# A change to a kernel

A Trainium2 kernel in raw Bass. Each change is traced through the code before it is run; then its result is given, and at the end why.

## The inputs

From the reference program:

~~~python
kernel_name = 'mk_decoder_postln_d1_seqx_r4_be45d5'
~~~

The reference program's inputs, by name, type and shape:

~~~text
x: float32 [16, 256, 256]
ctx_1024: float32 [16, 256, 256]
mask_BxS2_bk0: bool [16, 256]
L0_attn_W_in: float32 [2064, 256]
L0_attn_b_in: float32 [2064]
L0_attn_in_ln_w: float32 [256]
L0_attn_in_ln_b: float32 [256]
L0_attn_W_out: float32 [256, 512]
L0_attn_out_ln_w: float32 [256]
L0_attn_out_ln_b: float32 [256]
L0_attn_smear_factor: float32 [16]
L0_attn_log_scale: float32 [16]
L0_xattn_g1: float32 [256]
L0_xattn_b1: float32 [256]
L0_xattn_g2: float32 [256]
L0_xattn_b2: float32 [256]
L0_xattn_Wq: float32 [256, 1024]
L0_xattn_Wkv: float32 [256, 2048]
L0_xattn_Wout: float32 [1024, 256]
L0_ffn_Wr: float32 [256, 8]
L0_ffn_br: float32 [8]
L0_ffn_W1: float32 [8, 256, 1024]
L0_ffn_b1: float32 [8, 1024]
L0_ffn_W2: float32 [8, 1024, 256]
L0_ffn_b2: float32 [8, 256]
~~~

## The kernel

This version passes the check below. Parts that the changes do not touch are left out, as marked.

~~~python
from contextlib import ExitStack
import numpy as np
import concourse.bass as bass
from concourse import mybir
F32 = mybir.dt.float32
F32R = mybir.dt.float32r
U8 = mybir.dt.uint8
I32 = mybir.dt.int32
U32 = mybir.dt.uint32
ALU = mybir.AluOpType
ACT = mybir.ActivationFunctionType
AX_X = mybir.AxisListType.X
P = 128
B, S, D = 16, 256, 256
TC = S // P
KC = D // P
# ... lines 17 to 32 left out
E, F, TOP = 8, 1024, 2
T = B * S
FC = F // P
SLOTS = 256
N_TILES = (T * TOP + E * (SLOTS - 1)) // SLOTS
REGION = T
SPARE = E * REGION
JUNK = SPARE + (N_TILES + 1) * SLOTS
LIST = JUNK + E * REGION + S
SC = SLOTS // P
MAX_TILES = REGION // SLOTS
RING = 3
ROUNDS = N_TILES // RING
assert N_TILES % RING == 0
class Signal:
    def __init__(self, sem, per, start=None):
        self.sem, self.per = sem, per
        self.start = per if start is None else start
    def at(self, b, n):
        return b * self.per + (self.start + n)
def decoder_layer(nc, x, ctx_in, mask, w_in_t, w_out_t, wq, wkv, wout, cols, rows, heads_rows, y_bias, wr,
# ... lines 54 to 58 left out
    with stack:
        def sem(name):
            return stack.enter_context(nc.semaphore(name))
        def sig(name, per, start=None):
            return Signal(sem(name), per, start)
# ... lines 64 to 69 left out
        with ExitStack() as inner:
            def half(name, shape):
# ... lines 72 to 85 left out
def self_phase(nc, sem, sig, x, w_in_t, w_out_t, wq, wkv, wout, wr, cols, rows, heads_rows, y_bias, x1_dram, list_dram,
# ... lines 87 to 90 left out
    PROB_RING, PT_RING = 6, 4
    with ExitStack() as stack:
        def sb(name, shape, dt=F32):
            return stack.enter_context(nc.sbuf_tensor(name, shape, dt))
# ... lines 95 to 190 left out
        def _(sp):
            def rows_of(nb):
                return x[nb].rearrange("(c p) d -> p c d", p=P)
            def pass_wait(s, value):
                sp.wait_ge(s.sem, value)
                sp.sem_inc(passed["sp"], 1)
# ... lines 197 to 226 left out
            sp.dma_start(list_dram[0:JUNK, :].rearrange("(p n) a -> p (n a)", p=P), zero_list[:]).then_inc(list_zeroed, 16)
# ... lines 228 to 236 left out
            with sp.Fori(0, B) as b:
                pass_wait(zx_ready, zx_ready.at(b, 1))
                sp.dma_start(x_raw[:], rows_of((b + 2) % B)).then_inc(x_loaded.sem, 16)
                pass_wait(x_res_ready, x_res_ready.at(b, 1))
                sp.dma_start(x_again[:], rows_of(b)).then_inc(again_loaded.sem, 16)
                spread_early(b)
                pass_wait(x1_ready, x1_ready.at(b, 1))
# ... lines 244 to 251 left out
            for g in range(HPC):
                sp.wait_ge(parts_loaded[g].sem, parts_loaded[g].at(B - 1, parts_loaded[g].per))
        @block.gpsimd
        def _(pool):
# ... lines 256 to 278 left out
            def low_q(b):
                for n in range(2):
# ... lines 281 to 283 left out
                    pool.tensor_tensor(q_lo[:, m, :], q_t[:, m, :], q_hi[:, m, :].bitcast(F32), ALU.subtract).then_inc(q_split.sem, 1)
            def low_k(b):
                for n in range(2):
                    m = slice(2 * n, 2 * n + 2)
                    pool.wait_ge(k_hi_ready.sem, k_hi_ready.at(b, n + 1))
                    pool.tensor_tensor(k_lo[:, m, :], k_t[:, m, :], k_hi[:, m, :].bitcast(F32), ALU.subtract).then_inc(k_split.sem, 1)
# ... lines 290 to 313 left out
        def _(act):
# ... lines 315 to 322 left out
            for k in range(KC):
                nc.scalar.copy(win_hi[:, k, :], win_s[:, k, :]).then_inc(consts_a, 1)
# ... lines 325 to 329 left out
            def exps(b, u):
                act.wait_ge(score_taken.sem, score_taken.at(b, u + 1))
                slot = prob[:, u % PROB_RING, :]
# ... lines 333 to 336 left out
            def take_transposed(b, u):
                act.wait_ge(pt_filled.sem, pt_filled.at(b, u + 1))
                act.wait_ge(av_done.sem, av_done.at(b, u - PT_RING + 1))
                nc.scalar.copy(pt[:, u % PT_RING, :], ptb[u % 2][:, 0:3 * P]).then_inc(pt_taken[u % 2].sem, 1)
            def take_xt(b):
# ... lines 342 to 347 left out
                nc.scalar.copy(xn_hi[:], xn_t[:]).then_inc(xn_hi_ready.sem, 1)
            def take_y(b):
                filled(b, YP)
                taken(nc.scalar.activation(gate_tanh[:], proj[YP % 2][0:HEADS, 0:S], ACT.Tanh, bias=half_by[:, 0:1], scale=0.5), YP)
            def take_q(b, n):
                f = QP + n
                if n == 0:
                    act.wait_ge(q_split.sem, q_split.at(b - 1, 2))
                    for g in range(HPC):
                        act.wait_ge(parts_loaded[g].sem, parts_loaded[g].at(b - 1, parts_loaded[g].per))
# ... lines 358 to 372 left out
            def high_k(b, n):
                f = KP + n
                act.wait_ge(proj_taken[f % 2].sem, proj_taken[f % 2].at(b, f // 2 + 1))
                nc.scalar.copy(k_hi[:, 2 * n:2 * n + 2, :], k_t[:, 2 * n:2 * n + 2, :]).then_inc(k_hi_ready.sem, 1)
# ... lines 377 to 391 left out
                def part(b):
                    filled(b, WO + c)
                    act.wait_ge(out_used.sem, out_used.at(b - 1, 1))
                    taken(nc.scalar.copy(out_s[:, c, :], proj[(WO + c) % 2][:, 0:D]), WO + c)
# ... lines 396 to 406 left out
            for s in (exp_ready, *pt_taken):
                act.sem_inc(s.sem, s.per)
# ... lines 409 to 425 left out
        def _(dve):
# ... lines 427 to 450 left out
            for k in range(KC):
                dve.wait_ge(consts_a, 2 + k + 1)
                dve.tensor_tensor(win_lo[:, k, :], win_s[:, k, :], win_hi[:, k, :].bitcast(F32), ALU.subtract).then_inc(consts_v, 1)
# ... lines 454 to 456 left out
            for s in (residual_ready, x1_ready, x1_stored, out_used, score_taken, rden_ready, prob_ready):
                dve.sem_inc(s.sem, s.per)
# ... lines 459 to 476 left out
            def low_x(b):
                dve.wait_ge(xn_hi_ready.sem, xn_hi_ready.at(b, 1))
                dve.tensor_tensor(xn_lo[:], xn_t[:], xn_hi[:].bitcast(F32), ALU.subtract).then_inc(xn_split.sem, 1)
            def forget_gates(b):
# ... lines 481 to 485 left out
                for g in range(HPC):
                    dve.wait_ge(parts_loaded[g].sem, parts_loaded[g].at(b - 1, parts_loaded[g].per))
                dve.tensor_copy(pos_parts[0:HEADS, :], pos[:]).then_inc(pos_steps.sem, 1)
                dve.wait_ge(pos_steps.sem, pos_steps.at(b, 3))
                dve.tensor_tensor(pos_parts[32:32 + HEADS, :], pos[:], pos_parts[0:HEADS, :].bitcast(F32),
                                  ALU.subtract).then_inc(pos_steps.sem, 1)
# ... lines 492 to 523 left out
            def masked_scores(b, u):
                apart(pt_filled, pt_filled.at(b, u - PROB_RING + 1))
                apart(score_filled, score_filled.at(b, u + 1))
                slot, bank = prob[:, u % PROB_RING, :], score[u % 2]
# ... lines 528 to 534 left out
            def probabilities(b, u):
                dve.wait_ge(rden_ready.sem, rden_ready.at(b, u + 1))
                slot = prob[:, u % PROB_RING, :]
# ... lines 538 to 594 left out
        def _(pe):
# ... lines 596 to 643 left out
            def scores(b, u):
                g, m = divmod(u, EC)
                pe.wait_ge(score_taken.sem, score_taken.at(b, u - 1))
                if m == 0:
                    pe.wait_ge(parts_loaded[g].sem, parts_loaded[g].at(b - 1, parts_loaded[g].per))
# ... lines 649 to 672 left out
                def part(b):
                    pe.wait_ge(gated.sem, gated.at(b, 2))
                    bk_ = free(b, WO + c)
                    full(project(bk_[:, 0:D], lambda k: gated_t[:, k, c * P:(c + 1) * P], lambda k: wo[:, k, :], EC))
# ... lines 677 to 718 left out
def cross_phase(nc, sem, sig, ctx_in, mask, x1_dram, x2_dram, list_dram, ident, vx, pt, wq_s, wkv_s, wox, wr_s, col, row,
# ... lines 720 to 728 left out
    PROB_RING = 6
    QUADS = HEADS // 4
    with ExitStack() as stack:
        def sb(name, shape, dt=F32):
            return stack.enter_context(nc.sbuf_tensor("x_" + name, shape, dt))
        def bank(name):
            return stack.enter_context(nc.psum_tensor("x_" + name, [P, 512], F32))
        def signal(name, per, start=None):
# ... lines 737 to 739 left out
        before = sb("before", [P, P])
# ... lines 741 to 840 left out
        def _(sp):
            x1_rows, x2_rows = (a.rearrange("(b c p) d -> b p c d", c=TC, p=P) for a in (x1_dram, x2_dram))
            def pass_wait(s, value):
                sp.wait_ge(s.sem, value)
                sp.sem_inc(passed["sp"], 1)
# ... lines 846 to 855 left out
            with sp.Fori(0, B) as b:
                pass_wait(mask_ready, mask_ready.at(b - 1, 1))
                sp.dma_start(mask_raw[:], mask[(b + 1) % B].broadcast_to([P, S // 4])).then_inc(mask_loaded.sem, 16)
                pass_wait(zlat_ready, zlat_ready.at(b, 1))
                sp.dma_start(x1_raw[:], x1_rows[(b + 3) % (B + 1)]).then_inc(x1_loaded.sem, 16)
                pass_wait(zctx_ready, zctx_ready.at(b, 1))
                sp.dma_start(ctx_raw[:], context_of((b + 2) % B)).then_inc(ctx_loaded.sem, 16)
                pass_wait(x2_ready, x2_ready.at(b, 1))
# ... lines 864 to 872 left out
        def _(pool):
# ... lines 874 to 877 left out
            pool.iota(expert_i[:], pattern=[[1, E]], base=0, channel_multiplier=0).then_inc(consts, 1)
            pool.iota(token_i[:], pattern=[[P, TC]], base=-S, channel_multiplier=1).then_inc(consts, 1)
# ... lines 880 to 891 left out
            def low_keys(b):
                for n in range(2):
                    keys = slice(n * S, (n + 1) * S)
                    pool.wait_ge(keys_hi_ready.sem, keys_hi_ready.at(b, n + 1))
                    pool.tensor_tensor(keys_lo[:, :, keys], keys_t[n], keys_hi[:, :, keys].bitcast(F32),
                                       ALU.subtract).then_inc(keys_split.sem, 1)
# ... lines 898 to 901 left out
            def low_part(b, n):
                pool.wait_ge(high_ready.sem, high_ready.at(b, n + 1))
                lows_over(b, n)
                pool.tensor_tensor(part_of(n, q_lo, k_lo), whole_of(n), part_of(n, q_hi, k_hi).bitcast(F32),
                                   ALU.subtract).then_inc(low_ready.sem, 1)
            def scatter(b):
# ... lines 908 to 920 left out
                pool.wait_ge(scattered.sem, scattered.at(b, scattered.per))
                pool.sem_inc(scatter_over.sem, 1)
            for s in (scatter_over, token_steps):
                pool.sem_inc(s.sem, s.per)
# ... lines 925 to 948 left out
        def _(act):
# ... lines 950 to 953 left out
            def exps(b, u):
                act.wait_ge(score_taken.sem, score_taken.at(b, u + 1))
                slot = prob[:, u % PROB_RING, :]
                nc.scalar.activation(slot, slot, ACT.Exp, bias=low[:, u:u + 1], scale=-1.0,
                                     accum_out=den[:, u:u + 1]).then_inc(exp_ready.sem, 1)
            def take_transposed(b, u):
                act.wait_ge(pt_filled.sem, pt_filled.at(b, u + 1))
                act.wait_ge(av_done.sem, av_done.at(b, u // 4 - 1))
                nc.scalar.copy(pt[:, u % PX_RING, :], ptb[u % 2][:, :]).then_inc(pt_taken[u % 2].sem, 1)
            def take_values(b, m):
# ... lines 964 to 966 left out
                nc.scalar.copy(ox_t[:, m, :], av[m % 2][:, 0:S]).then_inc(av_taken[m % 2].sem, 1)
# ... lines 968 to 973 left out
            def take_keys_t(b, f, w, bias, n):
# ... lines 975 to 981 left out
                nc.scalar.copy(keys_hi[:, :, keys], keys_t[n]).then_inc(keys_hi_ready.sem, 1)
# ... lines 983 to 986 left out
            def high_part(b, n):
# ... lines 988 to 991 left out
                nc.scalar.copy(part_of(n, q_hi, k_hi), whole_of(n)).then_inc(high_ready.sem, 1)
# ... lines 993 to 997 left out
            def part(n):
                return lambda b: high_part(b, n)
            def v_part(fills, n, half):
                return lambda b: take_v(b, fills[n], n, half)
            for s in (exp_ready, margin_tanh_ready, *pt_taken, *av_taken):
                act.sem_inc(s.sem, s.per)
            act.wait_ge(consts, N_CONSTS)
            for hi, w in weights:
                nc.scalar.copy(hi, w).then_inc(weights_hi, 1)
# ... lines 1007 to 1034 left out
        def _(dve):
# ... lines 1036 to 1043 left out
            dve.memset(junk_off[:], float(JUNK)).then_inc(consts_v, 1)
# ... lines 1045 to 1047 left out
            dve.tensor_scalar(next_free[:], expert_no[:], float(REGION), float(JUNK), ALU.mult, ALU.add).then_inc(consts_v, 1)
# ... lines 1049 to 1051 left out
            for s in (residual_ready, x2_ready, x2_stored, score_taken, prob_ready, rden_ready, route_steps, margin_steps,
                      margin_ready, either_ready, slot_ready):
                dve.sem_inc(s.sem, s.per)
# ... lines 1055 to 1069 left out
            def input_normalised(b):
                for ln, n, z, raw, ready in ((LN_LAT, 1, zlat, x1_raw, zlat_ready), (LN_CTX, 0, zctx, ctx_raw, zctx_ready)):
                    dve.wait_ge(rstd_ready[ln].sem, rstd_ready[ln].at(b, NTH[ln]))
                    if not isinstance(b, int):
# ... lines 1074 to 1091 left out
            def take_part(b, n):
                f = KQ[n]
                if not (isinstance(b, int) and n < WHOLES):
# ... lines 1095 to 1097 left out
            def take_v(b, f, n, half):
                filled(b, f)
                last = (b, XC // 2) if half == 0 else (b - 1, XC)
                dve.wait_ge(av_done.sem, av_done.at(*last))
                taken(dve.tensor_copy(vx[:, n, 512 * half:512 * (half + 1)], proj[f % 2][:, :]), f)
            def spread_mask(b):
                dve.wait_ge(mask_loaded.sem, mask_loaded.at(b, 16))
                dve.wait_ge(score_taken.sem, score_taken.at(b, UNITS))
                dve.tensor_scalar(mask_add[:, 0:S], mask_raw[:].bitcast(U8), 1.0, -MASKED, ALU.subtract, ALU.mult).then_inc(mask_ready.sem, 1)
# ... lines 1107 to 1116 left out
            def probabilities(b, h):
                dve.wait_ge(rden_ready.sem, rden_ready.at(b, h + 1))
                for u in (2 * h, 2 * h + 1):
                    slot = prob[:, u % PROB_RING, :]
                    ins = dve.tensor_scalar(slot, slot, rden[:, u:u + 1], None, ALU.mult)
                ins.then_inc(prob_ready.sem, 1)
            def best_two(b):
# ... lines 1124 to 1147 left out
                dve.tensor_tensor(margin[:], best[:, :, 0], best[:, :, 1], ALU.subtract).then_inc(margin_ready.sem, 1)
                dve.tensor_tensor(either[:], chosen[:, :, 0, :], chosen[:, :, 1, :], ALU.add).then_inc(either_ready.sem, 1)
            def list_places(b):
# ... lines 1151 to 1162 left out
                dve.tensor_scalar(next_free[:], next_free[:], junk_off[:, 0:1], None, ALU.subtract)
# ... lines 1164 to 1170 left out
            def part(n):
                return lambda b: take_part(b, n)
            def v_part(fills, n, half):
                return lambda b: take_v(b, fills[n], n, half)
# ... lines 1175 to 1179 left out
            for n, ((hi, w), lo) in enumerate(zip(weights, weights_lo)):
                dve.wait_ge(weights_hi, n + 1)
                dve.tensor_tensor(lo, w, hi.bitcast(F32), ALU.subtract).then_inc(weights_split, 1)
# ... lines 1183 to 1191 left out
            with dve.Fori(0, B) as b:
# ... lines 1193 to 1206 left out
            dve.tensor_tensor(counts[:], next_free[:], expert_base[:], ALU.subtract).then_inc(counts_ready, 1)
        @block.tensor
        def _(pe):
# ... lines 1210 to 1251 left out
            def keys_of(b, f, n):
                if f == 0:
                    pe.wait_ge(keys_split.sem, keys_split.at(b, n + 1))
                chunk_pair(b, KQ[3 * f + n], (wkv_hi, wkv_lo), 2 * f * P, slice(n * S, (n + 1) * S))
            def queries(b, f):
                chunk_pair(b, KQ[3 * f + 2], (wq_hi, wq_lo), 2 * f * P, slice(S, N_KEYS))
            def values_of(b, fills, n, half):
                bk_ = free(b, fills[n])
                cols = slice(INNER + 512 * half, INNER + 512 * (half + 1))
# ... lines 1261 to 1284 left out
            def scores(b, i):
# ... lines 1286 to 1290 left out
                tokens = slice(c * P, (c + 1) * P)
                for a, z in ((0, 0), (1, 0), (0, 1)):
                    for o in range(2):
                        rows = slice(DH_X * o, DH_X * (o + 1))
# ... lines 1295 to 1325 left out
            def v_parts(fills, half):
                return [lambda b, n=n: values_of(b, fills, n, half) for n in range(NC)]
# ... lines 1328 to 1332 left out
            first, second = v_parts(V0, 0), v_parts(V1, 1)
# ... lines 1334 to 1337 left out
            for f in range(LT + 1, FILLS):
                if f in KQ:
                    kq[KQ.index(f)](-1)
                elif f in V0:
                    first[V0.index(f)](-1)
# ... lines 1343 to 1347 left out
            before_ = {1: second[1], 2: second[2], 4: last_values_and_context, 5: latents_transposed, 6: x2_transposed,
                       8: kq[1], 9: kq[2], 10: kq[3], 11: kq[4], 12: kq[6], 13: kq[7], 14: kq[8], 15: kq[9], 16: kq[10],
                       17: kq[11], 18: first[3]}
            after_ = {0: second[0], 1: output, 6: kq[0], 7: logits, 9: prefixes, 11: kq[5], 13: first[0], 15: first[1],
                      17: first[2]}
            scores(0, 0)
            with pe.Fori(0, B) as b:
# ... lines 1355 to 1370 left out
                    rest[f](B)
                else:
                    skip(B, f)
# ... lines 1374 to 1379 stand in the diff
        def bank(name):
            return stack.enter_context(nc.psum_tensor(name, [P, 512], F32))
        def sig(name, per, start=None):
            return Signal(sem(name), per, RING * per if start is None else start)
        tile_i = sb("tile_i", [P, N_TILES], I32)
        tile_no = sb("tile_no", [P, N_TILES])
# ... lines 1386 to 1391 left out
        is_past = sb("is_past", [P, N_TILES, E])
        past_tiles = sb("past_tiles", [P, N_TILES, E])
        expert_f = sb("expert_f", [P, N_TILES])
        first_f = sb("first_f", [P, N_TILES])
        expert_rows_f = sb("expert_rows_f", [P, N_TILES])
        tile_base = sb("tile_base", [P, N_TILES], I32)
        tile_expert = sb("tile_expert", [P, N_TILES], I32)
# ... lines 1399 to 1406 left out
        w1_half, w2_half = ([slice(n * size // HALVES, (n + 1) * size // HALVES) for n in range(HALVES)] for size in (KC, FC))
        w1_s = sb("w1_s", [P, KC, F])
        w2_s = sb("w2_s", [P, FC, D])
        w1_lo = [sb(f"w1_lo{i}", [P, KC, F], F32R) for i in range(RING)]
        w2_lo = [sb(f"w2_lo{i}", [P, FC, D], F32R) for i in range(RING)]
        b1_s = [sb(f"b1_s{i}", [P, FC]) for i in range(RING)]
        b2_s = [sb(f"b2_s{i}", [P, D]) for i in range(RING)]
        w1_hi = [sb(f"w1_hi{i}", [P, KC, F], F32R) for i in range(RING)]
        w2_hi = [sb(f"w2_hi{i}", [P, FC, D], F32R) for i in range(RING)]
        tokens = [sb(f"tokens{i}", [P, SC], I32) for i in range(RING)]
# ... lines 1417 to 1425 stand in the diff
        xb = [sb(f"xb{q}", [P, TC, D]) for q in range(2)]
        half_sum = sb("half_sum", [P, TC, D])
        res3 = sb("res3", [P, TC, D])
# ... lines 1429 to 1434 left out
        h_bank = [bank(f"h_bank{i}") for i in range(FC // 2)]
# ... lines 1436 to 1439 left out
        w1_loaded = [sig(f"w1_loaded{n}", 16, 0) for n in range(HALVES)]
        w2_loaded = [sig(f"w2_loaded{n}", 16, 0) for n in range(HALVES)]
        b1_loaded = [sig(f"b1_loaded{i}", 16, 0) for i in range(RING)]
        b2_loaded = [sig(f"b2_loaded{i}", 16, 0) for i in range(RING)]
        tokens_loaded = [sig(f"tokens_loaded{i}", 16, 0) for i in range(RING)]
        gathered = [sig(f"gathered{i}", 16 * SC, 0) for i in range(RING)]
        y_stored = [Signal(sem(f"y_stored{i}"), 16, 16) for i in range(RING)]
        xt_filled, xt_taken = sig("xt_filled", 1), sig("xt_taken", 1)
        h_filled, h_taken = sig("h_filled", FC // 2), sig("h_taken", FC // 2)
        y_filled, y_taken = sig("y_filled", 1), sig("y_taken", 1)
        xg_hi_ready, w1_hi_ready, w2_hi_ready = sig("xg_hi_ready", 1, 0), sig("w1_hi_ready", HALVES, 0), sig("w2_hi_ready", HALVES, 0)
        w1_split, w2_split = sig("w1_split", HALVES, 0), sig("w2_split", HALVES, 0)
        h_hi_ready, h_split = sig("h_hi_ready", FC // 2, 0), sig("h_split", FC // 2, 0)
# ... lines 1453 to 1455 left out
        out_stored = [Signal(sem(f"out_stored{q}"), 16, 16) for q in range(2)]
        sum_steps = Signal(sem("sum_steps"), 3, 6)
        stats3 = Signal(sem("stats3"), 1, 2)
# ... lines 1459 to 1464 stand in the diff
            def pass_wait(s, value):
# ... lines 1466 to 1514 stand in the diff
                if not isinstance(r, int):
                    pass_wait(sum_steps, sum_steps.at(b - 2, 2))
                sp.dma_start(xb[q][:], x2_rows[b + 1]).then_inc(xb_loaded[q].sem, 16)
            def store_out(r, q):
                b = 2 * r + q
                pass_wait(ob_ready, ob_ready.at(b, 1))
# ... lines 1521 to 1523 left out
            with sp.Fori(1, B // 2) as r:
# ... lines 1525 to 1532 left out
        def _(pool):
            pool.iota(tile_i[:], pattern=[[1, N_TILES]], base=0, channel_multiplier=0).then_inc(consts, 1)
            pool.iota(bound_i[:], pattern=[[SLOTS, MAX_TILES]], base=0, channel_multiplier=0).then_inc(consts, 1)
            pool.memset(half_e[:], -0.5).then_inc(consts, 1)
            pool.iota(region_i[:], pattern=[[REGION, E]], base=0, channel_multiplier=0).then_inc(consts, 1)
            pool.wait_ge(consts, 4)
            pool.tensor_copy(region[:], region_i[:]).then_inc(consts, 1)
            pool.tensor_copy(tile_no[:], tile_i[:]).then_inc(consts, 1)
# ... lines 1541 to 1573 stand in the diff
                b = 2 * r + q
                pool.wait_ge(slots_ready.sem, slots_ready.at(b, 1))
                pool.sem_inc(passed["pool"], 1)
                pool.wait_ge(sum_steps.sem, sum_steps.at(b - 2, 2))
                pool.sem_inc(passed["pool"], 1)
                for c in range(TC):
                    for j in range(TOP):
                        pool.indirect_dma_start(yb[q][:, c, j, :], None, y_dram, bass.IndirectOffsetOnAxis(
# ... lines 1582 to 1589 left out
            with pool.Fori(0, B // 2 - 1) as r:
# ... lines 1591 to 1594 left out
            rows(B // 2 - 1, 1)
            reciprocal_root(B - 2)
            reciprocal_root(B - 1)
# ... lines 1598 to 1643 stand in the diff
                dve.wait_ge(s.sem, value)
                dve.sem_inc(passed["dve"], 1)
            def step(ins, n):
# ... lines 1647 to 1654 left out
            step(dve.tensor_tensor(is_past[:], tile_no[:].unsqueeze(2).broadcast_to([P, N_TILES, E]),
                                   last_tile[:].unsqueeze(1).broadcast_to([P, N_TILES, E]), ALU.is_ge), 4)
            step(dve.tensor_tensor(past_tiles[:], is_past[:], tiles_of[:].unsqueeze(1).broadcast_to([P, N_TILES, E]),
# ... lines 1658 to 1661 left out
            step(dve.tensor_tensor(first_f[:], tile_no[:], first_f[:], ALU.subtract), 8)
            dve.tensor_scalar(tile_expert[:], expert_f[:], float(E - 1), None, ALU.min)
            step(dve.scalar_tensor_tensor(out=expert_rows_f[:], in0=first_f[:], scalar=float(SLOTS), in1=expert_rows_f[:],
                                          op0=ALU.mult, op1=ALU.add), 9)
            dve.tensor_copy(tile_base[:], expert_rows_f[:]).then_inc(plan, 1)
            own = slots[:, 1:B + 1, :, :].rearrange("p b c j -> p (b c j)")
            dve.memset(closing[:, 0:1], 0.0)
            dve.tensor_scalar(closing[:, 1:E], tiles_of[:, 0:E - 1], float(SLOTS), float(REGION), ALU.mult, ALU.subtract)
            step(dve.tensor_tensor(in_region[:], own.unsqueeze(2).broadcast_to([P, B * TC * TOP, E]),
                                   region[:].unsqueeze(1).broadcast_to([P, B * TC * TOP, E]), ALU.is_ge), 11)
            step(dve.tensor_tensor(gaps[:], in_region[:], closing[:].unsqueeze(1).broadcast_to([P, B * TC * TOP, E]),
                                   ALU.mult), 12)
            step(dve.tensor_reduce(gap[:], gaps[:], AX_X, ALU.add), 13)
# ... lines 1675 to 1731 stand in the diff
                                row_no[:, bass.ds(b, 1), :, :].rearrange("p o c j -> p (o c) j")).then_inc(slots_ready.sem, 1)
            def combine(r, q, last=False):
                b = 2 * r + q
                g = gates[:, b + 1, :, :] if isinstance(b, int) else gates[:, bass.ds(b + 1, 1), :, :].rearrange("p o c j -> p (o c) j")
                dve.wait_ge(xb_loaded[q].sem, xb_loaded[q].at(r, 16))
                dve.wait_ge(rows_back[q].sem, rows_back[q].at(r, rows_back[q].per))
# ... lines 1738 to 1758 left out
                for c in range(TC):
                    ins = dve.tensor_scalar(ob[q][:, c, :], res3[:, c, :], mv3[:, c, 0:1], rstd3[:, c:c + 1],
                                            ALU.subtract, ALU.mult)
# ... lines 1762 to 1764 left out
            with dve.Fori(0, B // 2 - 1) as r:
# ... lines 1766 to 1768 left out
                combine(B // 2 - 1, q, last=True)
        @block.tensor
        def _(pe):
# ... lines 1772 to 1780 stand in the diff
                        ins = transpose(xt_bank[:, k * SLOTS + c * P:k * SLOTS + (c + 1) * P],
# ... lines 1782 to 1789 stand in the diff
                for m in range(FC // 2):
                    pe.wait_ge(h_taken.sem, h_taken.at(t - 1, m + 1))
                    for n in range(2):
                        f = 2 * m + n
                        for k in range(KC):
                            for a, z in part_pairs:
# ... lines 1796 to 1804 stand in the diff
                    for f in range(FC):
                        if c == 0 and f % 2 == 0:
                            pe.wait_ge(h_split.sem, h_split.at(t, f // 2 + 1))
                        for a, z in part_pairs:
# ... lines 1809 to 1825 stand in the diff
    def a(name):
        return np.asarray(inputs[name])
    def by_partition(v):
# ... lines 1829 to 1832 left out
    arrays = {
# ... lines 1834 to 1851 left out
        "b1": a("L0_ffn_b1").reshape(E, FC, P).transpose(0, 2, 1),
# ... lines 1853 to 1862 left out
~~~

## The check

Each version is built for the chip and then run in the instruction-level simulator with its race detector on. The run must end, and the outputs must be finite and agree with the reference within bounds. A version can fail by a data race, a semaphore race, a deadlock, NaN or inf, wrong values, a read of memory that it has not written, or a refusal by the build. The simulator fills memory that was never written with NaN and refuses most reads of bytes that still belong to an earlier tile.

## Change 1, to the kernel above

~~~diff
--- before.py
+++ after.py
@@ -1374,6 +1374,9 @@
 def expert_phase(nc, sem, w1, b1, w2, b2, x2_dram, list_dram, out, ident, gates, slots, counts):
     y_dram = nc.dram_tensor("expert_rows", (N_TILES * SLOTS, D), F32).ap()
     HALVES = 2
+    H_RING = 2
+    AHEAD = 4
+    PAIR_ROUNDS = (N_TILES - AHEAD) // (RING * H_RING)
     with ExitStack() as stack:
         def sb(name, shape, dt=F32):
             return stack.enter_context(nc.sbuf_tensor(name, shape, dt))
@@ -1417,9 +1420,9 @@
         xg = [sb(f"xg{i}", [P, SC, D]) for i in range(RING)]
         xg_hi = [sb(f"xg_hi{i}", [P, KC, SLOTS], F32R) for i in range(RING)]
         xg_lo = [sb(f"xg_lo{i}", [P, KC, SLOTS], F32R) for i in range(RING)]
-        h_lo = sb("h_lo", [P, FC, SLOTS], F32R)
-        h_t = sb("h_t", [P, FC, SLOTS])
-        h_hi = sb("h_hi", [P, FC, SLOTS], F32R)
+        h_t = [sb(f"h_t{q}", [P, 2, SLOTS]) for q in range(2)]
+        h_hi = [sb(f"h_hi{q}", [P, FC, SLOTS], F32R) for q in range(H_RING)]
+        h_lo = [sb(f"h_lo{q}", [P, FC, SLOTS], F32R) for q in range(H_RING)]
         y_s = [sb(f"y_s{i}", [P, SC, D]) for i in range(RING)]
         own_slots = [sb(f"own_slots{q}", [P, TC, TOP], I32) for q in range(2)]
         yb = [sb(f"yb{q}", [P, TC, TOP, D]) for q in range(2)]
@@ -1459,6 +1462,21 @@
         var3_ready, rstd3_ready = Signal(sem("var3_ready"), 1, 2), Signal(sem("rstd3_ready"), 1, 2)
         ob_ready = Signal(sem("ob_ready"), 1, 2)
         N_PLAN = 10
+        class Tile:
+            def __init__(self, r, n):
+                self.r, self.n = r, n
+                self.t, self.turn = r * (RING * H_RING) + n, r * H_RING + n // RING
+                self.slot, self.half = n % RING, n % H_RING
+            def ahead(self, k):
+                return Tile(self.r, self.n + k)
+            def exists(self):
+                return not isinstance(self.t, int) or 0 <= self.t < N_TILES
+        def tiles_of_rounds(eng, first, body):
+            with eng.Fori(first, PAIR_ROUNDS) as r:
+                for n in range(RING * H_RING):
+                    body(Tile(r, n))
+            for n in range(PAIR_ROUNDS * RING * H_RING, N_TILES):
+                body(Tile(0, n))
         block = stack.enter_context(nc.Block())
         @block.sync
         def _(sp):
@@ -1466,49 +1484,64 @@
                 if not (isinstance(value, int) and value <= 0):
                     sp.wait_ge(s.sem, value)
                     sp.sem_inc(passed["sp"], 1)
-            def load_tokens(r, i):
-                base = sp.value_load(tile_base[0:1, bass.ds(r * RING + i, 1)], min_val=0, max_val=JUNK - SLOTS)
-                pass_wait(gathered[i], gathered[i].at(r, 0))
+            def load_tokens(tile):
+                t, i = tile.t, tile.slot
+                base = sp.value_load(tile_base[0:1, bass.ds(t, 1)], min_val=0, max_val=JUNK - SLOTS)
+                pass_wait(gathered[i], gathered[i].at(tile.turn - 1, gathered[i].per))
                 sp.dma_start(tokens[i][:], list_dram[bass.ds(base, SLOTS), :].rearrange("(p c) a -> p (c a)", p=P)).then_inc(tokens_loaded[i].sem, 16)
-            def load_w1(r, i):
-                t = r * RING + i
+            def load_w1(tile):
+                t, i = tile.t, tile.slot
                 e = sp.value_load(tile_expert[0:1, bass.ds(t, 1)], min_val=0, max_val=E - 1)
                 for n, part in enumerate(w1_half):
                     pass_wait(w1_split, w1_split.at(t - 1, n + 1))
                     sp.dma_start(w1_s[:, part, :], w1[e].rearrange("(k p) f -> p k f", p=P)[:, part, :]).then_inc(w1_loaded[n].sem, 16)
+            def load_b1(tile):
+                t, i = tile.t, tile.slot
+                e = sp.value_load(tile_expert[0:1, bass.ds(t, 1)], min_val=0, max_val=E - 1)
+                pass_wait(h_taken, h_taken.at(t - RING, FC // 2))
                 sp.dma_start(b1_s[i][:], b1[e]).then_inc(b1_loaded[i].sem, 16)
-            def load_w2(r, i):
-                t = r * RING + i
+            def load_w2(tile):
+                t, i = tile.t, tile.slot
                 e = sp.value_load(tile_expert[0:1, bass.ds(t, 1)], min_val=0, max_val=E - 1)
                 for n, part in enumerate(w2_half):
                     pass_wait(w2_split, w2_split.at(t - 1, n + 1))
                     sp.dma_start(w2_s[:, part, :], w2[e].rearrange("(k p) d -> p k d", p=P)[:, part, :]).then_inc(w2_loaded[n].sem, 16)
+            def load_b2(tile):
+                t, i = tile.t, tile.slot
+                e = sp.value_load(tile_expert[0:1, bass.ds(t, 1)], min_val=0, max_val=E - 1)
                 pass_wait(y_taken, y_taken.at(t - RING, 1))
                 sp.dma_start(b2_s[i][:], b2[e].broadcast_to([P, D])).then_inc(b2_loaded[i].sem, 16)
-            def load(r, i):
-                if not (isinstance(r, int) and r * RING + i == N_TILES - 1):
-                    load_tokens(r + (i + 1) // RING, (i + 1) % RING)
-                    load_w1(r + (i + 1) // RING, (i + 1) % RING)
-                load_w2(r, i)
-            def store(r, i):
-                t = r * RING + i
+            def store(tile):
+                t, i = tile.t, tile.slot
                 pass_wait(y_taken, y_taken.at(t, 1))
                 sp.dma_start(y_dram.rearrange("(t p c) d -> t p c d", p=P, c=SC)[t], y_s[i][:]).then_inc(y_stored[i].sem, 16)
+            def period(tile):
+                if tile.ahead(4).exists():
+                    load_tokens(tile.ahead(4))
+                if tile.ahead(-1).exists():
+                    store(tile.ahead(-1))
+                if tile.ahead(2).exists():
+                    load_b2(tile.ahead(2))
+                if tile.ahead(3).exists():
+                    load_b1(tile.ahead(3))
+                if tile.ahead(4).exists():
+                    load_w1(tile.ahead(4))
+                if tile.ahead(3).exists():
+                    load_w2(tile.ahead(3))
             sp.wait_ge(plan, N_PLAN)
-            load_tokens(0, 0)
-            load_w1(0, 0)
-            for i in range(RING):
-                load(0, i)
-            store(0, 0)
-            def load_and_store(r):
-                for i in range(RING):
-                    load(r, i)
-                    store(r - 1 + (i + 1) // RING, (i + 1) % RING)
-            with sp.Fori(1, ROUNDS - 1) as r:
-                load_and_store(r)
-            load_and_store(ROUNDS - 1)
-            for i in range(1, RING):
-                store(ROUNDS - 1, i)
+            for n in range(RING):
+                load_tokens(Tile(0, n))
+                load_w1(Tile(0, n))
+                load_b1(Tile(0, n))
+                load_w2(Tile(0, n))
+                if n < 2:
+                    load_b2(Tile(0, n))
+            load_tokens(Tile(0, RING))
+            load_w1(Tile(0, RING))
+            for n in range(RING * H_RING):
+                period(Tile(0, n))
+            tiles_of_rounds(sp, 1, period)
+            store(Tile(0, N_TILES - 1))
             x2_rows, out_rows = (a.rearrange("(b c p) d -> b p c d", c=TC, p=P) for a in (x2_dram, out))
             def load_x2(r, q):
                 b = 2 * r + q
@@ -1541,33 +1574,34 @@
             pool.tensor_copy(bound[:], bound_i[:]).then_inc(consts, 1)
             pool.sem_inc(var3_ready.sem, var3_ready.start)
             pool.sem_inc(rstd3_ready.sem, rstd3_ready.start)
-            def gather(r, i):
-                t = r * RING + i
-                pool.wait_ge(tokens_loaded[i].sem, tokens_loaded[i].at(r, 16))
+            def gather(tile):
+                t, i = tile.t, tile.slot
+                pool.wait_ge(tokens_loaded[i].sem, tokens_loaded[i].at(tile.turn, 16))
                 pool.sem_inc(passed["pool"], 1)
                 pool.wait_ge(xt_filled.sem, xt_filled.at(t - RING, 1))
                 pool.sem_inc(passed["pool"], 1)
                 for c in range(SC):
                     pool.indirect_dma_start(xg[i][:, c, :], None, x2_dram, bass.IndirectOffsetOnAxis(
                         ap=tokens[i][:, c:c + 1].bitcast(U32), axis=0)).then_inc(gathered[i].sem, 16)
-            def low_w2(r, i):
-                t = r * RING + i
-                for n, part in enumerate(w2_half):
-                    pool.wait_ge(w2_hi_ready.sem, w2_hi_ready.at(t, n + 1))
-                    pool.tensor_tensor(w2_lo[i][:, part, :], w2_s[:, part, :], w2_hi[i][:, part, :].bitcast(F32),
-                                       ALU.subtract).then_inc(w2_split.sem, 1)
-            def ahead(part, r, i, n):
-                part(r + (i + n) // RING, (i + n) % RING)
-            gather(0, 0)
-            gather(0, 1)
-            low_w2(0, 0)
-            with pool.Fori(0, ROUNDS - 1) as r:
-                for i in range(RING):
-                    ahead(gather, r, i, 2)
-                    ahead(low_w2, r, i, 1)
-            gather(ROUNDS - 1, 2)
-            low_w2(ROUNDS - 1, 1)
-            low_w2(ROUNDS - 1, 2)
+            def low_w2(tile, n):
+                t, i = tile.t, tile.slot
+                pool.wait_ge(w2_hi_ready.sem, w2_hi_ready.at(t, n + 1))
+                pool.tensor_tensor(w2_lo[i][:, w2_half[n], :], w2_s[:, w2_half[n], :], w2_hi[i][:, w2_half[n], :].bitcast(F32),
+                                  ALU.subtract).then_inc(w2_split.sem, 1)
+            def period(tile):
+                if tile.ahead(RING).exists():
+                    gather(tile.ahead(RING))
+                if tile.ahead(2).exists():
+                    for n in range(HALVES):
+                        low_w2(tile.ahead(2), n)
+            gather(Tile(0, 0))
+            for k in range(2):
+                gather(Tile(0, k + 1))
+                for n in range(HALVES):
+                    low_w2(Tile(0, k), n)
+            for n in range(RING * H_RING):
+                period(Tile(0, n))
+            tiles_of_rounds(pool, 1, period)
             for i in range(RING):
                 pool.wait_ge(y_stored[i].sem, y_stored[i].at(ROUNDS, 0))
             def rows(r, q):
@@ -1598,46 +1632,48 @@
         @block.scalar
         def _(act):
             act.sem_inc(h_taken.sem, h_taken.start)
-            def gelus(r, i):
-                t = r * RING + i
-                act.wait_ge(b1_loaded[i].sem, b1_loaded[i].at(r, 16))
-                act.wait_ge(y_filled.sem, y_filled.at(t - 1, 1))
+            def gelus(tile):
+                t, i, q = tile.t, tile.slot, tile.half
+                act.wait_ge(b1_loaded[i].sem, b1_loaded[i].at(tile.turn, 16))
+                act.wait_ge(y_filled.sem, y_filled.at(t - H_RING, 1))
                 for m in range(FC // 2):
+                    if not (isinstance(t, int) and 4 * t + m < 2):
+                        act.wait_ge(h_split.sem, h_split.at(t, m - 1))
                     act.wait_ge(h_filled.sem, h_filled.at(t, m + 1))
                     for n in range(2):
                         f = 2 * m + n
-                        ins = nc.scalar.activation(h_t[:, f, :], h_bank[m][:, n * SLOTS:(n + 1) * SLOTS], ACT.Gelu,
+                        ins = nc.scalar.activation(h_t[m % 2][:, n, :], h_bank[m][:, n * SLOTS:(n + 1) * SLOTS], ACT.Gelu,
                                                    bias=b1_s[i][:, f:f + 1])
                     ins.then_inc(h_taken.sem, 1)
                     act.wait_ge(h_taken.sem, h_taken.at(t, m + 1))
-                    nc.scalar.copy(h_hi[:, 2 * m:2 * m + 2, :], h_t[:, 2 * m:2 * m + 2, :]).then_inc(h_hi_ready.sem, 1)
-            def high_rows(r, i):
-                t = r * RING + i
+                    nc.scalar.copy(h_hi[q][:, 2 * m:2 * m + 2, :], h_t[m % 2][:]).then_inc(h_hi_ready.sem, 1)
+            def high_rows(tile):
+                t, i = tile.t, tile.slot
                 act.wait_ge(xt_filled.sem, xt_filled.at(t, 1))
                 act.wait_ge(h_filled.sem, h_filled.at(t - RING, FC // 2))
                 nc.scalar.copy(xg_hi[i][:].rearrange("p k s -> p (k s)"), xt_bank[:, :]).then_inc(xg_hi_ready.sem, 1)
-            def high_w1(r, i):
-                t = r * RING + i
+            def high_w1(tile):
+                t, i = tile.t, tile.slot
                 act.wait_ge(h_filled.sem, h_filled.at(t - RING, FC // 2))
                 for n, part in enumerate(w1_half):
                     act.wait_ge(w1_loaded[n].sem, w1_loaded[n].at(t, 16))
                     nc.scalar.copy(w1_hi[i][:, part, :], w1_s[:, part, :]).then_inc(w1_hi_ready.sem, 1)
-            def ahead(part, r, i, n):
-                part(r + (i + n) // RING, (i + n) % RING)
-            high_rows(0, 0)
-            high_w1(0, 0)
-            high_w1(0, 1)
-            with act.Fori(0, ROUNDS - 1) as r:
-                for i in range(RING):
-                    gelus(r, i)
-                    ahead(high_rows, r, i, 1)
-                    ahead(high_w1, r, i, 2)
-            gelus(ROUNDS - 1, 0)
-            high_rows(ROUNDS - 1, 1)
-            high_w1(ROUNDS - 1, 2)
-            gelus(ROUNDS - 1, 1)
-            high_rows(ROUNDS - 1, 2)
-            gelus(ROUNDS - 1, 2)
+            def period(tile):
+                if tile.ahead(3).exists():
+                    high_w1(tile.ahead(3))
+                if tile.ahead(1).exists():
+                    gelus(tile.ahead(1))
+                if tile.ahead(2).exists():
+                    high_rows(tile.ahead(2))
+            high_w1(Tile(0, 0))
+            high_rows(Tile(0, 0))
+            high_w1(Tile(0, 1))
+            gelus(Tile(0, 0))
+            high_rows(Tile(0, 1))
+            high_w1(Tile(0, 2))
+            for n in range(RING * H_RING):
+                period(Tile(0, n))
+            tiles_of_rounds(act, 1, period)
         @block.vector
         def _(dve):
             def apart(s, value):
@@ -1675,57 +1711,63 @@
             step(dve.tensor_tensor(row_no[:].rearrange("p b c j -> p (b c j)"), own, gap[:], ALU.add), 14)
             for s in (xt_taken, y_taken, slots_ready, sum_steps, stats3, ob_ready, *y_stored, *out_stored):
                 dve.sem_inc(s.sem, s.start)
-            def low_rows(r, i):
-                t = r * RING + i
+            def low_rows(tile):
+                t, i = tile.t, tile.slot
                 dve.wait_ge(xg_hi_ready.sem, xg_hi_ready.at(t, 1))
                 dve.tensor_tensor(xg_lo[i][:].rearrange("p k s -> p (k s)"), xt_bank[:, :],
                                   xg_hi[i][:].bitcast(F32).rearrange("p k s -> p (k s)"), ALU.subtract).then_inc(xt_taken.sem, 1)
-            def high_w2(r, i):
-                t = r * RING + i
+            def high_w2(tile, n):
+                t, i = tile.t, tile.slot
                 dve.wait_ge(y_filled.sem, y_filled.at(t - RING, 1))
-                for n, part in enumerate(w2_half):
-                    dve.wait_ge(w2_loaded[n].sem, w2_loaded[n].at(t, 16))
-                    dve.tensor_copy(w2_hi[i][:, part, :], w2_s[:, part, :]).then_inc(w2_hi_ready.sem, 1)
-            def low_w1(r, i):
-                t = r * RING + i
+                dve.wait_ge(w2_loaded[n].sem, w2_loaded[n].at(t, 16))
+                dve.tensor_copy(w2_hi[i][:, w2_half[n], :], w2_s[:, w2_half[n], :]).then_inc(w2_hi_ready.sem, 1)
+            def low_w1(tile):
+                t, i = tile.t, tile.slot
                 for n, part in enumerate(w1_half):
                     dve.wait_ge(w1_hi_ready.sem, w1_hi_ready.at(t, n + 1))
                     dve.tensor_tensor(w1_lo[i][:, part, :], w1_s[:, part, :], w1_hi[i][:, part, :].bitcast(F32),
                                       ALU.subtract).then_inc(w1_split.sem, 1)
-            def low_hidden(r, i):
-                t = r * RING + i
-                for m in range(FC // 2):
-                    f = slice(2 * m, 2 * m + 2)
-                    dve.wait_ge(h_hi_ready.sem, h_hi_ready.at(t, m + 1))
-                    dve.tensor_tensor(h_lo[:, f, :], h_t[:, f, :], h_hi[:, f, :].bitcast(F32), ALU.subtract).then_inc(h_split.sem, 1)
-            def take_y(r, i):
-                t = r * RING + i
-                dve.wait_ge(b2_loaded[i].sem, b2_loaded[i].at(r, 16))
-                dve.wait_ge(y_stored[i].sem, y_stored[i].at(r, 0))
+            def low_hidden(tile, m):
+                t, q = tile.t, tile.half
+                f = slice(2 * m, 2 * m + 2)
+                dve.wait_ge(h_hi_ready.sem, h_hi_ready.at(t, m + 1))
+                dve.tensor_tensor(h_lo[q][:, f, :], h_t[m % 2][:], h_hi[q][:, f, :].bitcast(F32), ALU.subtract).then_inc(h_split.sem, 1)
+            def take_y(tile):
+                t, i = tile.t, tile.slot
+                dve.wait_ge(b2_loaded[i].sem, b2_loaded[i].at(tile.turn, 16))
+                dve.wait_ge(y_stored[i].sem, y_stored[i].at(tile.turn, 0))
                 dve.wait_ge(y_filled.sem, y_filled.at(t, 1))
                 dve.tensor_tensor(y_s[i][:], y_bank[i][:, :].rearrange("p (c d) -> p c d", c=SC),
                                   b2_s[i][:].unsqueeze(1).broadcast_to([P, SC, D]), ALU.add).then_inc(y_taken.sem, 1)
-            def ahead(part, r, i, n):
-                part(r + (i + n) // RING, (i + n) % RING)
-            low_w1(0, 0)
-            low_rows(0, 0)
-            high_w2(0, 0)
-            low_w1(0, 1)
-            with dve.Fori(0, ROUNDS - 1) as r:
-                for i in range(RING):
-                    low_hidden(r, i)
-                    ahead(low_rows, r, i, 1)
-                    ahead(high_w2, r, i, 1)
-                    ahead(low_w1, r, i, 2)
-                    take_y(r, i)
-            for i in range(RING):
-                low_hidden(ROUNDS - 1, i)
-                if i + 1 < RING:
-                    low_rows(ROUNDS - 1, i + 1)
-                    high_w2(ROUNDS - 1, i + 1)
-                if i + 2 < RING:
-                    low_w1(ROUNDS - 1, i + 2)
-                take_y(ROUNDS - 1, i)
+            def period(tile):
+                if tile.ahead(-1).exists():
+                    take_y(tile.ahead(-1))
+                if tile.ahead(3).exists():
+                    low_w1(tile.ahead(3))
+                for m in range(FC // 2):
+                    if tile.ahead(2).exists():
+                        if m % 2 == 0:
+                            high_w2(tile.ahead(2), m // 2)
+                    if tile.ahead(1).exists():
+                        low_hidden(tile.ahead(1), m)
+                if tile.ahead(2).exists():
+                    low_rows(tile.ahead(2))
+            low_w1(Tile(0, 0))
+            low_rows(Tile(0, 0))
+            low_w1(Tile(0, 1))
+            for m in range(FC // 2):
+                if m % 2 == 0:
+                    high_w2(Tile(0, 0), m // 2)
+                low_hidden(Tile(0, 0), m)
+            low_rows(Tile(0, 1))
+            low_w1(Tile(0, 2))
+            for m in range(FC // 2):
+                if m % 2 == 0:
+                    high_w2(Tile(0, 1), m // 2)
+            for n in range(RING * H_RING):
+                period(Tile(0, n))
+            tiles_of_rounds(dve, 1, period)
+            take_y(Tile(0, N_TILES - 1))
             def places(r, q):
                 b = 2 * r + q
                 dve.tensor_copy(own_slots[q][:], row_no[:, b, :, :] if isinstance(b, int) else
@@ -1772,9 +1814,9 @@
             for s in (xt_filled, h_filled, y_filled):
                 pe.sem_inc(s.sem, s.start)
             matmul, transpose = nc.tensor.matmul, nc.tensor.transpose
-            def rows_transposed(r, i):
-                t = r * RING + i
-                pe.wait_ge(gathered[i].sem, gathered[i].at(r, gathered[i].per))
+            def rows_transposed(tile):
+                t, i = tile.t, tile.slot
+                pe.wait_ge(gathered[i].sem, gathered[i].at(tile.turn, gathered[i].per))
                 pe.wait_ge(xt_taken.sem, xt_taken.at(t - 1, 1))
                 for k in range(KC):
                     for c in range(SC):
@@ -1782,8 +1824,8 @@
                                         xg[i][:, c, k * P:(k + 1) * P], ident[:])
                 ins.then_inc(xt_filled.sem, 1)
             part_pairs = ((0, 0), (0, 1), (1, 0))
-            def first_product(r, i):
-                t = r * RING + i
+            def first_product(tile):
+                t, i = tile.t, tile.slot
                 w, xs = (w1_hi[i], w1_lo[i]), (xg_hi[i], xg_lo[i])
                 pe.wait_ge(w1_split.sem, w1_split.at(t, HALVES))
                 pe.wait_ge(xt_taken.sem, xt_taken.at(t, 1))
@@ -1796,9 +1838,9 @@
                                 ins = matmul(h_bank[m][:, n * SLOTS:(n + 1) * SLOTS], w[a][:, k, f * P:(f + 1) * P],
                                              xs[z][:, k, :], start=(k == 0 and a + z == 0), stop=(k == KC - 1 and a == 1))
                     ins.then_inc(h_filled.sem, 1)
-            def second_product(r, i):
-                t = r * RING + i
-                h, w = (h_hi, h_lo), (w2_hi[i], w2_lo[i])
+            def second_product(tile):
+                t, i, q = tile.t, tile.slot, tile.half
+                h, w = (h_hi[q], h_lo[q]), (w2_hi[i], w2_lo[i])
                 pe.wait_ge(w2_split.sem, w2_split.at(t, HALVES))
                 pe.wait_ge(y_taken.sem, y_taken.at(t - RING, 1))
                 for c in range(SC):
@@ -1809,17 +1851,16 @@
                             ins = matmul(y_bank[i][:, c * D:(c + 1) * D], h[a][:, f, c * P:(c + 1) * P], w[z][:, f, :],
                                          start=(f == 0 and a + z == 0), stop=(f == FC - 1 and a == 1))
                 ins.then_inc(y_filled.sem, 1)
-            rows_transposed(0, 0)
-            with pe.Fori(0, ROUNDS - 1) as r:
-                for i in range(RING):
-                    first_product(r, i)
-                    rows_transposed(r + (i + 1) // RING, (i + 1) % RING)
-                    second_product(r, i)
-            for i in range(RING):
-                first_product(ROUNDS - 1, i)
-                if i + 1 < RING:
-                    rows_transposed(ROUNDS - 1, i + 1)
-                second_product(ROUNDS - 1, i)
+            def period(tile):
+                if tile.ahead(1).exists():
+                    first_product(tile.ahead(1))
+                if tile.ahead(2).exists():
+                    rows_transposed(tile.ahead(2))
+                second_product(tile)
+            rows_transposed(Tile(0, 0))
+            first_product(Tile(0, 0))
+            rows_transposed(Tile(0, 1))
+            tiles_of_rounds(pe, 0, period)
 def kernel(**inputs):
     from concourse import bacc
     from concourse.bass_utils import run_bass_kernel_spmd
~~~

### Trace

1. Hunks in order.
 - Constants `H_RING`, `AHEAD`, `PAIR_ROUNDS`.
 - Buffers: `h_t` becomes two [P,2,256] halves; `h_hi` and `h_lo` become two full copies each.
 - `Tile` and `tiles_of_rounds`, which index slots, halves and turns.
 - SP: the loads are split (`load_b1` and `load_b2` apart), now 2 to 4 tiles ahead, with a new wait on `h_taken`.
 - Pool: gather 3 ahead, `low_w2` 2 ahead.
 - ACT: `gelus` waits on `h_split` and on `y_filled` of t-2, and runs one tile ahead.
 - DVE: `high_w2` by halves interleaved with `low_hidden`, and `take_y` one tile late.
 - PE: the first product runs ahead of the second.

2. Constants. N_TILES = (8192 + 2040)//256 = 39, ROUNDS = 13, PAIR_ROUNDS = 35//6 = 5. Does a loop run out of range? The largest loop tile is 4*6+5 = 29, and `ahead(4)` gives 33. The tail covers 30 to 38 with `Tile(0, n)`, whose turn n//3 and slot n%3 are right. For `ahead(-1)` at n = 0: t = 6r-1, turn = 2r-1, slot 2, half 1; all agree with t. Symbolic `exists()` is always true, and every such tile lies in 0..33 (PE starts at r = 0 but only looks forward). Indices close.

3. Coverage. SP prologue: tokens and w1 for 0..3, b1 and w2 for 0..2, b2 for 0..1. Period n adds tokens and w1 n+4, b1 and w2 n+3, b2 n+2, store n-1; `store(Tile(0, N_TILES - 1))` closes with 38. Pool prologue: gathers 0..2 and `low_w2` 0..1, then n+3 and n+2. ACT: w1 0..2, rows 0..1, gelus 0, then n+3, n+2, n+1. DVE: w1 0..2, rows 0..1, hidden 0, w2 0..1, then n+3, n+2, n+1, n+2, and y n-1 with a final 38. PE: first 0, rows 0..1, then n+1, n+2, second n. Each tile occurs exactly once on each engine, so counters match tile numbers.

4. Is `h_t` overwritten too early? `h_split.at(t, m - 1)` = 4t+m-1. At t=0, m=2 this is 1, so `low_hidden(0,0)` has read half 0. At t=1, m=0 it is 3, which is `low_hidden(0,2)`, again half 0. The two skipped waits (t=0, m=0 and 1) have no former user. ACT's own earlier copy from that half precedes the same `h_split` increment through `h_hi_ready`. The read after write inside ACT keeps `act.wait_ge(h_taken.sem, h_taken.at(t, m + 1))`. The reuse is ordered.

5. `h_hi[q]` and `h_lo[q]`, q = t%2. The former reader is second product t-2, and ACT waits `y_filled.at(t - H_RING, 1)`. At t=0 that is -2+3+1 = 2, below the initial 3. DVE writes `h_lo[q]` only after `h_hi_ready.at(t, m + 1)`, hence after that wait. PE reads after `h_split.at(t, f // 2 + 1)` at c=0, which covers both parts. No read of unwritten bytes.

6. The b1 reload: `h_taken.at(t - RING, FC // 2)` = 4(t-3)+16 = 4t+4, exactly the initial 12 plus tiles 0..t-3. At t=0 it is 4, which ACT's initial 12 satisfies. b2 waits `y_taken` of t-3; `w1_s` and `w2_s` wait the splits of t-1 half by half; tokens wait `gathered.at(turn - 1, 32)` = 32*turn. For turn 0 the value is 0 and is skipped. The DMA semaphores never have two loads in flight that could fill one count: each next load follows the wait by the consumer of the previous one.

7. Ring buffers three deep: `w1_hi`, `xg_hi` after `h_filled` of t-3; `w1_lo`, `xg_lo` after the high part's signal; `w2_hi` after `y_filled` of t-3, now waited in each half; `w2_lo` through `w2_hi_ready`; `xg` after `xt_filled` of t-3; `y_s` after `y_stored.at(turn, 0)`. All hold with the longer lookahead.

8. PSUM: `xt_bank` is read by ACT, then by DVE after `xg_hi_ready`, then rewritten after `xt_taken.at(t - 1, 1)`. `h_bank[m]` is rewritten after `h_taken.at(t - 1, m + 1)`, and y banks after `y_taken` of t-3. The Trainium skill raises an error when two engines share a bank and quadrant at once; these waits keep the three engines apart.

9. Startup deadlock? SP `load_w2(1)` waits `w2_split` 1 and 2, which need DVE `high_w2(0, ·)`. That stands after `low_w1(1)`, whose w1 SP has already issued. Between the halves stand `low_hidden(0,0..1)`, needing gelus 0: b1 0 is loaded, and first product 0 needs only w1 0 and rows 0. `load_w2(2)` needs `low_w2(1)`: DVE rows 1, `low_w1(2)`, `high_w2(1)`, with w1 2 and tokens 2 issued earlier. `load_w1(3)` needs `low_w1(2)`. It advances.

10. Period n. `store(n-1)` needs `take_y(n-1)`, first in DVE period n, hence second product n-1 (PE period n-1) and DVE period n-1. That DVE period needs w1 n+2 and w2 n+1 from SP period n-2, and gelus n, which needs second product n-2. `load_w1(n+4)` needs DVE `low_w1(n+3)`, whose load was SP period n-1. `load_w2(n+3)` needs `high_w2(n+2)` both halves, with `low_hidden(n+1)` between; that needs gelus n+1, needing second product n-1 and first product n+1, with rows n+1 from DVE period n-1. Gelus m=2 needs `low_hidden` m=0, ahead of the second half of w2, whose load was SP period n-1. Every edge points to earlier work. In the last trips (35..38) only existing tiles are issued, and Pool's `y_stored.at(ROUNDS, 0)` = 224 is reached by 16 + 13*16.

11. Space. The h buffers go from 24576 to 4096+16384+16384 = 36864 bytes per partition. Printed rest: w1_s and w2_s 16384, four weight rings 98304, b1 and b2 3168, xg trio 18432, y_s 6144, yb 8192, xb 4096, half_sum and res3 4096, is_past and past_tiles 2496, five tile arrays printed by shape plus two more 1092. Sum with h: 199268. Left-out lines hold ob (4096 if it is two [P,TC,D]), in_region and gaps (2048 each by their use), and small tables; about 209 to 210 thousand against about 212,800 usable. This seems to fit with some 3 KiB, but the left-out shapes prevent an exact total. PSUM stays at 8 banks and no semaphore is added.

12. New operands: h_t halves are [P,2,256] F32 against a matching [P,2,256] slice of h_hi; SBUF only for DVE, PSUM input only for ACT. Legal. More `value_load` calls per SP period use more registers, each short-lived; nothing printed shows a limit.

13. Weighing: no race, cycle or count error was found. The riskiest new access is the two-deep `h_t` overwrite, closed by `act.wait_ge(h_split.sem, h_split.at(t, m - 1))`. The remaining doubt is the tight SBUF total. A pass is expected.

Verdict before the run: it passes the check (chance of passing: 83 in 100).

### Result

The version passed the check. It also gave the right result on a Trainium2 chip.

## Why change 1 passed

A near version deadlocked:

~~~text
DeadlockException: Deadlock detected!
simulate(): machine quiescent with 9 timeline(s) still parked — deadlock:
  Core 0: SP waits for PL, PL waits for SP.
  The program has branches, so an instruction said to be still to come may never run.
  Core 0: SP is stuck at I-4483 (EventSemaphore, just before kernel.py:1508): w2_split (Sem238) is 0 and must be >= 1. PL I-6610 (TensorTensor, kernel.py:1589) would add 1, but comes 6 instructions after I-6600, where PL is stuck; 41 more instructions would add to it.
[cut]
~~~

From that version to this one:

~~~diff
--- before.py
+++ after.py
@@ -1595,9 +1595,9 @@
                     for n in range(HALVES):
                         low_w2(tile.ahead(2), n)
-            for n in range(RING):
-                gather(Tile(0, n))
-            for tile in (Tile(0, 0), Tile(0, 1)):
+            gather(Tile(0, 0))
+            for k in range(2):
+                gather(Tile(0, k + 1))
                 for n in range(HALVES):
-                    low_w2(tile, n)
+                    low_w2(Tile(0, k), n)
             for n in range(RING * H_RING):
                 period(Tile(0, n))
~~~

The place most easily broken is the Pool prologue, against SP's issue order. SP runs tokens, w1, b1, w2 and b2 of tile 0, then the same for tile 1, and only then `load_tokens(Tile(0, 2))`. Inside tile 1, `load_w2` waits `w2_split.at(0, 1)` = 1, and only Pool's `low_w2(Tile(0, 0), 0)` can give that.

Pool must therefore reach `low_w2` of tile 0 before it waits for tokens 2. The line `gather(Tile(0, k + 1))`, inside the loop with `low_w2(Tile(0, k), n)`, does this: gathers 0 and 1, `low_w2` 0, gather 2, `low_w2` 1. Tokens 1 are issued before w2 of tile 1. Gather 3 needs tokens 3, which SP issues after `load_w2(Tile(0, 2))`; that waits counts 3 and 4, and `low_w2` 1 already stands ahead of gather 3.

The near version issued all three gathers first. Its message fits: SP is stuck with `w2_split` at 0 needing 1, and I-6610, which would add 1, comes after I-6600, where Pool is stuck. I-6600 is likely the `tokens_loaded` wait of gather 2; the message does not name its semaphore. The rule comes from the code: each engine's stream runs in order, so a wait must not precede the increment that its own producer waits for.

The trace in hindsight. The forecast was right. Steps 9 and 10 decided it with the startup and period walks. Step 9 left the prologue risk half closed: "which need DVE `high_w2(0, ·)`" omits Pool, whose `low_w2` 0 does the increment and must precede gather 2. It then takes "tokens 2 issued earlier" without tracing Pool's order.

Step 13 named the `h_t` overwrite as riskiest; the near run failed in the Pool prologue.

Step 11 is false in "five tile arrays printed by shape plus two more": seven are printed by shape, 7 × 156 = 1092, so its total of 199268 stands as a sum of the listed items. Its list of the printed rest leaves out `tokens` (24 bytes) and `own_slots` (32 bytes), too little to matter. Its closing estimate rested on left-out shapes; the successful build settles that doubt, as well as step 12's about registers.

To carry over. When a prologue is reordered to run loads further ahead, walk each engine's stream in issue order through the first tiles, and check that no wait for a later tile's load stands before the increment that the loading engine needs to reach that load.
